# A change to a kernel

A Trainium2 kernel in raw Bass. Each change is traced through the code before it is run; then its result is given, and at the end why.

## The inputs

From the reference program:

~~~python
kernel_name = 'mk_adaln_ffn_d1_seqx_r4_611d1b'
_drawn_inputs = setup_inputs
def setup_inputs(seed: int=0):
    np.random.seed(seed)
    _w = jnp.asarray
    def _rec_inputs():
        import jax
        import jax.numpy as jnp
        _rk = jax.random.key(seed)
        x = -7.109e-05 + 0.9999 * jax.random.normal(jax.random.fold_in(_rk, 1), (64, 64, 1024), jnp.float32)
        _lenS = 64 - jax.random.randint(jax.random.fold_in(_rk, 7), (64,), 0, max(1, 64 // 4) + 1, jnp.int32)
        _lenS2 = 64 - jax.random.randint(jax.random.fold_in(_rk, 8), (64,), 0, max(1, 64 // 4) + 1, jnp.int32)
        itok_B_0_15 = jax.random.randint(jax.random.fold_in(_rk, 11), (64,), 0, 16, jnp.int32)
        return (x, itok_B_0_15)
    x, itok_B_0_15 = _rec_inputs()
    def _L0_cond_setup():
        import jax, jax.numpy as jnp
        import numpy as np
        NUM_CONDITIONS = 16
        IN_CH = 64
        OUT_CH = 64
        B = 64
        T = 1024
        key = jax.random.key(seed)
        k_x, k_w, k_c = jax.random.split(key, 3)
        x = jax.random.normal(k_x, (B, IN_CH, T), dtype=jnp.float32)
        bound = float(np.sqrt(6.0 / IN_CH))
        weights = jax.random.uniform(k_w, (NUM_CONDITIONS, IN_CH, OUT_CH), dtype=jnp.float32, minval=-bound, maxval=bound)
        condition = jax.random.randint(k_c, (B,), 0, NUM_CONDITIONS, dtype=jnp.int64)
        return {'x': x, 'weights': weights, 'condition': condition}
    _L0_cond_all = _L0_cond_setup()
    _L0_cond_in = {k: v for k, v in _L0_cond_all.items() if k in ('weights',)}
    del _L0_cond_all
    def _L0_ffn_setup():
        import jax, jax.numpy as jnp
        import numpy as np
        TOP_K = 2
        key = jax.random.key(seed)
        k0, k1, k2 = jax.random.split(key, 3)
        B, S, D, H, E = (4, 512, 1024, 1024, 8)
        sc = 1.0 / np.sqrt(D).astype(np.float32)
        x = jax.random.normal(k0, (B, S, D), dtype=jnp.float32)
        W_gate = jax.random.normal(k1, (D, E), dtype=jnp.float32) * sc
        b_gate = jnp.zeros((E,), dtype=jnp.float32)
        W_e = jax.random.normal(k2, (E, D, H), dtype=jnp.float32) * sc
        b_e = jnp.zeros((E, H), dtype=jnp.float32)
        return {'x': x, 'W_gate': W_gate, 'b_gate': b_gate, 'W_e': W_e, 'b_e': b_e}
    _L0_ffn_all = _L0_ffn_setup()
    _L0_ffn_in = {k: v for k, v in _L0_ffn_all.items() if k in ('W_gate', 'b_gate', 'W_e', 'b_e')}
    del _L0_ffn_all
    return {'x': x, 'itok_B_0_15': itok_B_0_15, 'L0_cond_weights': _L0_cond_in['weights'], 'L0_ffn_W_gate': _L0_ffn_in['W_gate'], 'L0_ffn_b_gate': _L0_ffn_in['b_gate'], 'L0_ffn_W_e': _L0_ffn_in['W_e'], 'L0_ffn_b_e': _L0_ffn_in['b_e']}
def setup_inputs(seed=0):
    import zlib
    import numpy as np
    out = dict(_drawn_inputs(seed))
    spreads = {'L0_ffn_b_gate': (0.0, 0.1), 'L0_ffn_b_e': (0.0, 0.1)}
    factors = {}
    for name, (base, spread) in spreads.items():
        noise = np.random.default_rng([zlib.crc32(name.encode()), seed]).standard_normal(out[name].shape)
        drawn = base * np.exp(spread * noise) if base else spread * noise
        out[name] = jnp.asarray(drawn.astype(out[name].dtype))
    for name, factor in factors.items():
        out[name] = (out[name] * factor).astype(out[name].dtype)
    return out
~~~

## The kernel

This version passes the check below. Parts that the changes do not touch are left out, as marked.

~~~python
from contextlib import ExitStack
import numpy as np
import concourse.bass as bass
from concourse import mybir
from concourse.alu_op_type import AluOpType as ALU
P = 128
F32, F32R, BF16 = mybir.dt.float32, mybir.dt.float32r, mybir.dt.bfloat16
I32, U32 = mybir.dt.int32, mybir.dt.uint32
ACTF = mybir.ActivationFunctionType
AX = mybir.AxisListType
BANK = 512
class Chain:
    def __init__(self, eng, sem):
        self.eng, self.sem, self.n = eng, sem, 0
    def __call__(self, ins):
        self.n += 1
        ins.then_inc(self.sem, 1)
        self.eng.wait_ge(self.sem, self.n)
def build(nc, x, itok, cond_w, gate_w, gate_b, exp_w, exp_b, out, y_dram, table):
    B, C, D = x.shape
    NCOND = cond_w.shape[0]
    E, _, H = exp_w.shape
    TOK = B * C
    PAIR = P // C
    KD = D // P
    NH = H // BANK
    NTILE = TOK // P
# ... lines 28 to 38 stand in the diff
    DQ = D // Q
    WARM = 40
    LAND = 16 * 2 * G
    RAW = 4
    HALF = RAW * H
    SURE = 2 * TOK // P
# ... lines 45 to 48 left out
    slots_by = table.rearrange("(i c a) o -> i c (a o)", i=R, a=Q)
    w_rows = exp_w.rearrange("e (k p) h -> (e k p) h", p=P)
    with ExitStack() as ctx:
        def sb(name, shape, dt=F32):
            return ctx.enter_context(nc.sbuf_tensor(name, shape, dt))
        def pb(name, shape, dt=F32):
            return ctx.enter_context(nc.psum_tensor(name, shape, dt))
        def sem(name):
            return ctx.enter_context(nc.semaphore(name))
        w_hi = sb("w_hi", [P, 4 * HALF], F32R)
        w_lo = sb("w_lo", [P, 4 * HALF], F32R)
        ys = sb("ys", [P, G, D])
        raw = sb("raw", [P, RAW, H])
        rows = sb("rows", [P, G, D])
        a_hi = sb("a_hi", [P, 2, D], F32R)
        a_lo = sb("a_lo", [P, 2, D], F32R)
        bias = sb("bias", [P, 2 * H])
# ... lines 66 to 69 left out
        first = sb("first", [P, EARLY], U32)
        first_to = sb("first_to", [P, EARLY], U32)
        behind = sb("behind", [P, EARLY])
        part_q = sb("part_q", [P, 1])
        part_n = sb("part_n", [P, 1])
        ident = sb("ident", [P, P])
        tile_e = sb("tile_e", [1, NL], I32)
# ... lines 77 to 104 stand in the diff
        cw = raw[:, 3, :].rearrange("p (n c) -> p n c", n=NCOND)
        bd = raw[:, 2, 0:G * P].rearrange("p (g c) -> p g c", g=G)
        ones_f = raw[:, 2, G * P:G * P + P]
        before = raw[:, 2, G * P + P:G * P + P + P // 2].bitcast(BF16)
        ones = raw[:, 2, G * P + P + P // 2:G * P + 2 * P].bitcast(BF16)
# ... lines 110 to 115 stand in the diff
            at = used[0]
            used[0] += n
            return words[0:parts, at:at + n]
        L = word(G * E).rearrange("p (g e) -> p g e", g=G)
        L2 = word(G * E).rearrange("p (g e) -> p g e", g=G)
        eq = word(G * E).rearrange("p (g e) -> p g e", g=G)
        oh = word(2 * G * E).rearrange("p (r g e) -> p r g e", r=2, g=G)
# ... lines 123 to 129 stand in the diff
        LT = words[0:2 * E, used[0]:used[0] + G * P]
        ge = ge_at.rearrange("p (t e) -> p t e", t=NL)
        assert used[0] - B + max(NL * (E - 1), B + G * P) <= COLS * Q
        lines = idx_row[:, :].bitcast(F32)
        sums = lines[0:1, 0:2 * NL].rearrange("p (r t) -> p r t", r=2)
        it_f = lines[0:1, 2 * NL:3 * NL]
        it_i = lines[0:1, 0:NL].bitcast(I32)
        halves = ge_at[:, 0:NL]
        assert 3 * NL <= COLS
        psO = [pb(f"psO{i}", [P, D]) for i in range(2)]
        psT = pb("psT", [P, KD, P])
# ... lines 141 to 144 left out
        def gate_side(w, g, s=None):
            at = w[:, (g % 2) * (G * D) + 2 * HALF:(g % 2 + 1) * (G * D) + 2 * HALF]
            at = at.rearrange("p (k c) -> p k c", k=KD)
            return at if s is None else at[:, :, s * P:(s + 1) * P]
        s_xin = [sem(f"s_xin{i}") for i in range(G)]
        s_xout = [sem(f"s_xout{i}") for i in range(G)]
        s_yout = [sem(f"s_yout{i}") for i in range(G)]
        s_raw0 = [sem(f"s_raw0{i}") for i in range(RAW)]
# ... lines 153 to 159 stand in the diff
        s_fill, s_spare, s_const, s_clr, s_dve = sem("s_fill"), sem("s_spare"), sem("s_const"), sem("s_clr"), sem("s_dve")
        s_bd0, s_bd, s_y, s_yc = sem("s_bd0"), sem("s_bd"), sem("s_y"), sem("s_yc")
        s_t, s_thi, s_tc = sem("s_t"), sem("s_thi"), sem("s_tc")
        s_gw2, s_g, s_LT, s_u = sem("s_gw2"), sem("s_g"), sem("s_LT"), sem("s_u")
        s_mask, s_rank, s_rr, s_adr, s_sched = sem("s_mask"), sem("s_rank"), sem("s_rr"), sem("s_adr"), sem("s_sched")
        s_hi, s_split, s_bias = sem("s_hi"), sem("s_split"), sem("s_bias")
        s_un, s_to = sem("s_un"), sem("s_to")
        s_zt, s_ahi, s_alo, s_mm = sem("s_zt"), sem("s_ahi"), sem("s_alo"), sem("s_mm")
        s_bo, s_out, s_add = sem("s_bo"), sem("s_out"), sem("s_add")
        s_tab, s_idx, s_ixg, s_ixs, s_sp, s_step = (
            sem("s_tab"), sem("s_idx"), sem("s_ixg"), sem("s_ixs"), sem("s_sp"), sem("s_step"))
        STORES = range(1, NG - 1)
        left = [(0, 0), (0, 2)] + [(g, 0) for g in STORES] + [(NG - 1, 0), (NG - 1, 2)]
        assert 2 * len(left) + STORED * len(STORES) == NTILE
        SPLITS = {2: 0, 3: 2, 5: 4, 6: 6}
        def tile(i, c):
# ... lines 176 to 182 stand in the diff
                with eng.If(n > t):
                    do()
            return there
# ... lines 186 to 192 stand in the diff
                def load(n):
                    sp.dma_start(rows[:, n % G, :], x_rows[n * P:(n + 1) * P, :]).then_inc(s_xin[n % G], 16)
                def store(g, s):
                    sp.wait_ge(s_xin[s], g * 16 + 16)
                    n = g * G + s
                    sp.dma_start(out[n * P:(n + 1) * P, :], rows[:, s, :]).then_inc(s_xout[s], 16)
                def turn(g):
                    for s in range(G):
                        if g in STORES and s < STORED:
                            store(g, G - STORED + s)
                        sp.wait_ge(s_y, g * G + s + 1)
                        if g in STORES and s >= G - STORED:
                            sp.wait_ge(s_xout[s], (g - STORES[0] + 1) * 16)
# ... lines 206 to 212 left out
                def copy(c):
                    g, s = left[c]
                    if c >= 2:
                        sp.wait_ge(s_copy[c % 2], c // 2 * 16)
                    at = slice((g * G + s) * P, (g * G + s + 2) * P)
                    sp.dma_start(out[at, :], x_rows[at, :]).then_inc(s_copy[c % 2], 16)
                sp.dma_start(cond, itok).then_inc(s_cw, 16)
                for i in range(PAIR):
                    sp.dma_start(cw[C * i:C * (i + 1), :, :], cond_w.rearrange("n c d -> c n d")).then_inc(s_cw, 16)
                for s in range(G):
                    load(s)
                    if s == 0:
                        sp.dma_start(gb[:, :], gate_b.partition_broadcast(P)).then_inc(s_gb, 16)
                for g in range(NG - 1):
                    turn(g)
# ... lines 228 to 243 stand in the diff
                        sp.wait_ge(s_split, KD + k - RAW + 1)
                    load_chunk(1, k)
                with sp.Fori(2, E, 1) as e:
                    for k in range(KD):
                        sp.wait_ge(s_split, e * KD + (k - RAW + 1))
                        sp.sem_inc(s_sp, 1)
                        load_chunk(e, k)
                    sp.wait_ge(s_split, e * KD + 1)
                    sp.sem_inc(s_sp, 1)
                    load_bias(e)
                sp.wait_ge(s_bias, 16 * E)
            @block.gpsimd
            def _(pool):
# ... lines 257 to 274 left out
                def load_first(k):
# ... lines 276 to 279 left out
                    if k >= RAW:
                        pool.wait_ge(s_split, k - RAW + 1)
                    pool.dma_start(chunk[k % RAW], w_rows[k * P:(k + 1) * P, :]).then_inc(s_raw0[k % RAW], 16)
                def route(g):
                    pool.wait_ge(s_adr, g + 1)
                    for r in range(2):
                        for s in range(G):
                            n = g * G + s
                            pool.indirect_dma_start(
                                out=table, out_offset=bass.IndirectOffsetOnAxis(ap=adr[:, g, r, s:s + 1], axis=0),
                                in_=toks[:, n:n + 1], in_offset=None).then_inc(s_sc[g], 16)
                def early(t):
                    pool.wait_ge(s_first[max(0, t - 2)], 16 * Q)
                    upto = max(t + 2, NG - 4)
                    if t == 0:
                        pool.wait_ge(s_spare, 32)
# ... lines 296 to 306 stand in the diff
                    slot = m % 2
                    c = pool.value_load(tile_c[0:1, bass.ds(n, 1)], min_val=0, max_val=COLS - 1)
                    nc.gpsimd.tensor_copy(idx_g[:, slot:slot + 1, :], idx_all[:, bass.ds(c, 1), :]).then_inc(s_ixg, 1)
                    pool.wait_ge(s_ixg, n - (EARLY - 1))
                    pool.sem_inc(s_step, 1)
                    for a in range(Q):
                        pool.indirect_dma_start(
                            out=rows[:, slot, a * DQ:(a + 1) * DQ], out_offset=None, in_=y_parts,
                            in_offset=bass.IndirectOffsetOnAxis(ap=idx_g[:, slot, a:a + 1], axis=0)
                            ).then_inc(s_yg[slot], 16)
                def regather(t):
                    pool.wait_ge(s_zt, t[0] - (EARLY + 1))
                    gather(t)
                def scatter_early(t):
# ... lines 321 to 327 stand in the diff
                def scatter(t):
                    n, half, m = t
                    pool.wait_ge(s_add, n * 16)
                    c = pool.value_load(tile_c[0:1, bass.ds(n, 1)], min_val=0, max_val=COLS - 1)
                    nc.gpsimd.tensor_copy(idx_s[:, m:m + 1], idx_row[:, bass.ds(c, 1)]).then_inc(s_ixs, 1)
                    pool.wait_ge(s_ixs, n - (EARLY - 1))
                    pool.wait_ge(s_out, n + 1)
                    pool.sem_inc(s_step, 1)
                    pool.indirect_dma_start(
                        out=out, out_offset=bass.IndirectOffsetOnAxis(ap=idx_s[:, m:m + 1], axis=0),
                        in_=o_sb[m], in_offset=None, compute_op=ALU.add).then_inc(s_add, 16)
                for k in range(RAW):
                    load_first(k)
                route(0)
                route(1)
                for k in range(RAW, KD):
# ... lines 344 to 385 stand in the diff
                pool.wait_ge(s_add, pool.value_load(tiles_n[0:1, 0:1], min_val=SURE, max_val=NT) * 16)
            @block.tensor
            def _(pe):
                def product(n):
# ... lines 390 to 394 left out
                    for h in range(D // BANK):
                        last = nc.tensor.matmul(psO[s % 2][:, h * BANK:(h + 1) * BANK], bd[:, s, :],
                                                rows[:, s, h * BANK:(h + 1) * BANK], start=True, stop=True)
                    last.then_inc(s_y, 1)
                def transposes(n):
                    at = place(n)
                    if n < NTILE:
                        pe.wait_ge(s_yc, n + 1)
                    else:
                        pe.wait_ge(s_un, n - NTILE + 1)
                    for k in range(KD):
                        b = k // (KD // 2)
                        if at and k % (KD // 2) == 0:
                            pe.wait_ge(s_tc, (at - 1) * 2 + b + 1)
                        s = n % G if n < NTILE else n % 2
                        last = nc.tensor.transpose(psT[:, k, :], ys[:, s, k * P:(k + 1) * P], ident[:, :])
                        if k % (KD // 2) == KD // 2 - 1:
                            last.then_inc(s_t, 1)
                def gate(g, part):
                    if part == 0:
                        if g:
                            pe.wait_ge(s_LT, g)
                        pe.wait_ge(s_tc, (place(g * G + G - 1) + 1) * 2)
                    for k in range(part * (KD // 2), (part + 1) * (KD // 2)):
                        nc.tensor.matmul(psG[0:2 * E, :], wg2[:, k, :], gate_side(w_hi, g)[:, k, :],
                                         start=(k == 0), stop=False, skip_group_check=True)
                        last = nc.tensor.matmul(psG[0:E, :], wg2[:, k, 0:E], gate_side(w_lo, g)[:, k, :],
                                                start=False, stop=(k == KD - 1), skip_group_check=True)
                    if part == 1:
                        last.then_inc(s_g, 1)
                def unstack(g):
# ... lines 426 to 428 left out
                    for s in range(G):
                        at = sums_at.start + s * E
                        last = nc.tensor.matmul(psR[:, at:at + E], LT[:, s * P:(s + 1) * P], stack[:, :],
                                                start=True, stop=True)
                    last.then_inc(s_u, 1)
                def ranks(g):
# ... lines 435 to 437 left out
                    last = nc.tensor.matmul(psR[:, ranks_at], ones, seen[:, 0:G, :].rearrange("p g e -> p (g e)"),
                                            start=False, stop=True)
                    if g in FLOOR or g == NG - 1:
                        last = nc.tensor.matmul(psR[:, total_at], ones, seen[:, G, :], start=True, stop=True)
                    last.then_inc(s_rank, 1)
                def products(t, e, slot, hooks={}):
                    n, half, m = t
                    p = m % 2
                    for k in range(KD):
# ... lines 447 to 450 left out
                        for a, ws in ((a_hi, (w_hi, w_lo)), (a_lo, (w_hi,))):
                            for w in ws:
                                for h in range(NH):
                                    last = nc.tensor.matmul(
# ... lines 455 to 459 left out
                def early_products(t, hooks={}):
# ... lines 461 to 465 left out
                    pe.wait_ge(s_split, RAW)
                    products(tile(0, t), 0, 0, hooks)
                def all_products(t):
                    n, half, m = t
                    e = pe.value_load(tile_e[0:1, bass.ds(n, 1)], min_val=0, max_val=E - 1)
                    slot = pe.snap((e % 2) * (2 * HALF))
                    pe.wait_ge(s_alo, n - (EARLY - 1))
                    pe.wait_ge(s_split, e * KD + RAW)
                    pe.wait_ge(s_bo, n - 1)
                    products(t, e, slot)
                def turn(g):
                    for s in range(G):
# ... lines 478 to 486 stand in the diff
                        if s == 0 and g > 1:
# ... lines 488 to 493 stand in the diff
                product(0)
                product(1)
                transposes(0)
                pe.wait_ge(s_gw2, 1)
                for g in range(NG):
                    turn(g)
# ... lines 500 to 506 stand in the diff
                    early_products(t - 1)
# ... lines 508 to 520 stand in the diff
                    for kh in range(2):
                        act.dma_start(wg[kp * R:(kp + 1) * R, :, :].rearrange("p (q h) e -> p h q e", h=2)[:, kh],
                                      gate_w.rearrange("(h k q j) e -> k h j q e", h=2, k=Q, q=Q)[kp][kh]
# ... lines 524 to 531 left out
                def diagonal(s):
                    for i in range(PAIR):
                        c = act.snap(regs[s * PAIR + i], min_val=0, max_val=NCOND - 1)
                        at = slice(C * i, C * (i + 1))
                        nc.scalar.copy(bd[at, s, C * i:C * (i + 1)],
                                       cw[at, bass.ds(c, 1), :].rearrange("p o c -> p (o c)")).then_inc(s_bd, 1)
                def high(n):
                    g = n // G
                    if n < NTILE and g >= 2:
                        act.wait_ge(s_g, g - 1)
                    if n >= NTILE + 2:
                        act.wait_ge(s_mm, n - NTILE - 1)
                    for b in range(2):
                        act.wait_ge(s_t, place(n) * 2 + b + 1)
                        ks = slice(b * (KD // 2), (b + 1) * (KD // 2))
                        to = gate_side(w_hi, g, n % G) if n < NTILE else \
                            a_hi[:, n % 2, :].rearrange("p (k c) -> p k c", k=KD)
                        nc.scalar.copy(to[:, ks, :], psT[:, ks, :]).then_inc(s_thi, 1)
                def logits_out(g):
                    act.wait_ge(s_g, g + 1)
                    nc.scalar.copy(LT, psG[0:2 * E, :]).then_inc(s_LT, 1)
                def split_first(k):
                    act.wait_ge(s_raw0[k % RAW], (k // RAW + 1) * 16)
                    nc.scalar.copy(w_hi[:, k * H:(k + 1) * H], chunk[k % RAW]).then_inc(s_hi, 1)
                def split_hi(h):
                    for k in range(RAW):
                        at = ((h + 2) % 4) * HALF + k * H
                        act.wait_ge(s_raw[k], h * 16 + 16)
                        nc.scalar.copy(w_hi[:, bass.ds(at, H)], raw[:, k, :]).then_inc(s_hi, 1)
                def unfold(t):
# ... lines 562 to 573 stand in the diff
                    for s in range(G):
                        n = g * G + s
                        act.wait_ge(s_y, n + 1)
                        if g:
                            act.wait_ge(s_yout[s], g * 16)
# ... lines 579 to 584 stand in the diff
                        act.dma_start(y_dram[P + n * P:P + (n + 1) * P, :], ys[:, s, :]).then_inc(s_yout[s], 16)
                        if s == G - 1 and g:
                            logits_out(g - 1)
                        if g < NG - 1:
# ... lines 589 to 596 stand in the diff
                                      allow_slow_non_contiguous=True).then_inc(s_first[c - 2], 16)
                def relu(t):
                    n, half, m = t
                    act.wait_ge(s_bo, n + 1)
                    nc.scalar.activation(o_sb[m], o_sb[m], ACTF.Relu, scale=0.5).then_inc(s_out, 1)
                def parts(t):
                    n, half, m = t
                    act.wait_ge(s_zt, n - (EARLY - 1))
                    act.wait_ge(s_mm, n - 1)
                    nc.scalar.copy(a_hi[:, m % 2, :], ys[:, m % 2, :]).then_inc(s_ahi, 1)
                conditions(0)
                for s in range(G):
# ... lines 609 to 639 stand in the diff
                    with act.While(lambda: act.snap(reg) < target):
                        split_hi(act.snap(reg))
                        act.reg_add(reg, reg, 1)
                def needed(n):
                    e = act.value_load(tile_e[0:1, bass.ds(n, 1)], min_val=0, max_val=E - 1)
                    split_to(act.snap(e * 2))
                def ahead(n):
                    to = act.value_load(tile_s[0:1, bass.ds(n, 1)], min_val=0, max_val=2 * E)
# ... lines 648 to 650 left out
                def step(i, c, run):
                    v = i * 4 + c
                    run(v, lambda: parts(tile(i, c)))
# ... lines 654 to 666 stand in the diff
                own = Chain(dve, s_dve)
                V = nc.vector
# ... lines 669 to 677 left out
                dve.wait_ge(s_gw, 2 * Q * 16)
# ... lines 679 to 684 left out
                def low(n):
                    g = n // G
                    if n >= NTILE + 2:
                        dve.wait_ge(s_mm, n - NTILE - 1)
                    for b in range(2):
                        ks = slice(b * (KD // 2), (b + 1) * (KD // 2))
                        dve.wait_ge(s_thi, place(n) * 2 + b + 1)
                        if n < NTILE:
                            to, part = gate_side(w_lo, g, n % G), gate_side(w_hi, g, n % G)
                        else:
                            to = a_lo[:, n % 2, :].rearrange("p (k c) -> p k c", k=KD)
                            part = a_hi[:, n % 2, :].rearrange("p (k c) -> p k c", k=KD)
                        V.tensor_tensor(to[:, ks, :], psT[:, ks, :], part[:, ks, :], ALU.subtract).then_inc(s_tc, 1)
# ... lines 698 to 701 left out
                def split_lo(h):
                    for k in range(RAW):
                        at = ((h + 2) % 4) * HALF + k * H
# ... lines 705 to 711 left out
                def choose(g, r):
                    src = (L, L2)[r]
# ... lines 714 to 727 left out
                def slots(g):
# ... lines 729 to 745 left out
                    if g in FLOOR:
# ... lines 747 to 749 left out
                        own(V.tensor_tensor(seen[:, G, 0:1], seen[:, G, 0:1], short_i[:, :], ALU.add))
                def turn(g):
# ... lines 752 to 760 stand in the diff
                    logits(g - 1)
                    choose(g - 1, 0)
                    if g < NG - 1:
                        low(g * G + G)
# ... lines 765 to 794 left out
                def to_out(to, src, empty):
                    own(V.tensor_scalar(empty, src, float(P), float(TOK + P), ALU.is_lt, ALU.mult))
                    own(V.scalar_tensor_tensor(to, src, -float(P), empty, ALU.add, ALU.add))
                def finish(t, e):
                    n, half, m = t
# ... lines 800 to 803 left out
                def finish_early(t):
                    if t >= OS:
                        dve.wait_ge(s_add, (t - OS + 1) * 16)
                    elif t >= 2:
                        dve.wait_ge(s_yout[t], 16 * NG)
                    finish(tile(0, t), 0)
                def turn_rows(t):
                    n, half, m = t
                    p = m % 2
                    dve.wait_ge(s_yg[p], turns(t) * (Q * 16))
                    V.transpose(ys[:, p, :].rearrange("p (k a i) -> p k a i", k=KD, a=Q),
                                rows[:, p, :].rearrange("p (a k j) -> p k a j", k=KD, a=Q)).then_inc(s_zt, 1)
                def returned(t):
                    dve.wait_ge(s_alo, t[0] - (EARLY + 1))
                    turn_rows(t)
                def parts(t):
                    n, half, m = t
                    p = m % 2
                    dve.wait_ge(s_ahi, n - (EARLY - 1))
                    V.tensor_tensor(a_lo[:, p, :], ys[:, p, :], a_hi[:, p, :], ALU.subtract).then_inc(s_alo, 1)
                for n in range(G + 1):
                    low(n)
                dve.wait_ge(s_gb, 16)
# ... lines 827 to 835 stand in the diff
                choose(NG - 1, 1)
                masks()
                slots(NG - 1)
                schedule()
                finish_early(0)
# ... lines 841 to 849 stand in the diff
                    at = slice(q * R, (q + 1) * R)
                    own(V.tensor_copy(idx_row[at, :], idx_all[at, :, q]))
                dve.wait_ge(s_yout[OS - 1], 16 * NG)
# ... lines 853 to 863 stand in the diff
                    with dve.While(lambda: dve.snap(reg) < target):
                        split_lo(dve.snap(reg))
                        dve.reg_add(reg, reg, 1)
                def needed(n):
                    e = dve.value_load(tile_e[0:1, bass.ds(n, 1)], min_val=0, max_val=E - 1)
# ... lines 869 to 879 left out
                def step(i, c, run):
                    v = i * 4 + c
                    run(v, lambda: parts(tile(i, c)))
# ... lines 883 to 901 stand in the diff
    import numpy as _np
    import concourse.bacc as _bacc
# ... lines 904 to 917 left out
    y_dram = nc.dram_tensor("y_rows", (tokens + P, features), F32).ap()
    table = nc.dram_tensor("slot_table", (experts * tokens, 1), U32).ap()
# ... lines 920 to 922 left out
~~~

## The check

Each version is built for the chip and then run in the instruction-level simulator with its race detector on. The run must end, and the outputs must be finite and agree with the reference within bounds. A version can fail by a data race, a semaphore race, a deadlock, NaN or inf, wrong values, a read of memory that it has not written, or a refusal by the build. The simulator fills memory that was never written with NaN and refuses most reads of bytes that still belong to an earlier tile.

## Change 1, to the kernel above

~~~diff
--- before.py
+++ after.py
@@ -28,11 +28,11 @@
     G = 4
     NG = NTILE // G
     STORED = 2
-    EARLY = 5
-    FLOOR = {NG - 5: EARLY - 2, NG - 4: EARLY - 1, NG - 3: EARLY}
+    EARLY = 6
+    FLOOR = {NG - 5: EARLY - 3, NG - 4: EARLY - 2, NG - 3: EARLY - 1, NG - 2: EARLY}
     TPE = TOK // P
     NT = 2 * TOK // P + E - 1 + EARLY
-    NL = NT + 4
+    NL = NT + 7
     COLS = E * TPE
     Q = 4
     R = P // Q
@@ -77,28 +77,13 @@
         tile_s = sb("tile_s", [1, NL], I32)
         tile_c = sb("tile_c", [1, NL], I32)
         tiles_n = sb("tiles_n", [1, 1], I32)
-        gb = sb("gb", [P, E])
+        wg2 = sb("wg2", [P, KD, 2 * E], F32R)
         stack = sb("stack", [2 * E, E])
-        rev = sb("rev", [P, E])
-        rev_i = sb("rev_i", [P, E], I32)
         toks = sb("toks", [P, NTILE], U32)
-        top = sb("top", [P, G])
-        w12 = sb("w12", [P, 2, G])
         mask = sb("mask", [P, G, E], BF16)
         seen = sb("seen", [P, G + 1, E], BF16)
-        rank_f = sb("rank_f", [P, 2, G])
-        rank = sb("rank", [P, 2, G], I32)
-        rank_tile = sb("rank_tile", [P, 2, G], I32)
-        rank_row = sb("rank_row", [P, 2, G], I32)
-        col = sb("col", [P, 2, G])
         short = sb("short", [P, 1])
         short_i = sb("short_i", [P, 1], I32)
-        cnt_f = sb("cnt_f", [1, E])
-        cnt_i = sb("cnt_i", [1, E], I32)
-        ntile_i = sb("ntile_i", [1, E], I32)
-        ntile = sb("ntile", [1, E])
-        prefix = sb("prefix", [1, 2, 2 * E])
-        jump = sb("jump", [1, E])
         warm = sb("warm", [1, 2])
         turned = ys
         o_sb = [rows[:, 2, :], rows[:, 3, :], ys[:, 2, :], ys[:, 3, :]]
@@ -110,6 +95,27 @@
         spare = raw[0:R, 1, :].bitcast(U32)
         zero = bias[:, H:2 * H]
         chunk = [raw[:, 0, :], raw[:, 1, :], bias[:, 0:H], bias[:, H:2 * H]]
+        taken = [G * P + 2 * P]
+        def small(n):
+            at = taken[0]
+            taken[0] += n
+            return raw[:, 2, at:at + n]
+        gb = small(E)
+        rev = small(E)
+        rev_i = small(E).bitcast(I32)
+        top = small(G)
+        w12 = small(2 * G).rearrange("p (r s) -> p r s", r=2)
+        rank_f = small(2 * G).rearrange("p (r s) -> p r s", r=2)
+        rank = small(2 * G).bitcast(I32).rearrange("p (r s) -> p r s", r=2)
+        rank_tile = small(2 * G).bitcast(I32).rearrange("p (r s) -> p r s", r=2)
+        rank_row = small(2 * G).bitcast(I32).rearrange("p (r s) -> p r s", r=2)
+        col = small(2 * G).rearrange("p (r s) -> p r s", r=2)
+        cnt_f = small(E)[0:1]
+        cnt_i = small(E)[0:1].bitcast(I32)
+        ntile_i = small(E)[0:1].bitcast(I32)
+        ntile = small(E)[0:1]
+        prefix = small(4 * E)[0:1].rearrange("p (r e) -> p r e", r=2)
+        jump = small(E)[0:1]
         words = idx_all[:, :, :].rearrange("p c a -> p (c a)").bitcast(F32)
         used = [0]
         def word(n, parts=P):
@@ -123,7 +129,6 @@
         picked_at = word(2 * G * E)
         picked = picked_at.rearrange("p (r g e) -> p r g e", r=2, g=G)
         wg = picked_at.rearrange("p (k e) -> p k e", e=E)
-        wg2 = a_hi[:, 1, 0:2 * KD * E].rearrange("p (k e) -> p k e", e=2 * E)
         adr = word(NG * 2 * G).bitcast(U32).rearrange("p (g r s) -> p g r s", g=NG, r=2)
         ge_at = words[0:1, used[0]:used[0] + NL * (E - 1)]
         cond = word(B, parts=1).bitcast(I32)
@@ -153,7 +158,7 @@
         s_raw = [sem(f"s_raw{i}") for i in range(RAW)]
         s_copy = [sem(f"s_copy{i}") for i in range(2)]
         s_sc = [sem(f"s_sc{i}") for i in range(NG)]
-        s_first = [sem(f"s_first{i}") for i in range(3)]
+        s_first = [sem(f"s_first{i}") for i in range(4)]
         s_yx = [sem(f"s_yx{i}") for i in range(2)]
         s_yg = [sem(f"s_yg{i}") for i in range(2)]
         s_cw, s_gw, s_gb = sem("s_cw"), sem("s_gw"), sem("s_gb")
@@ -176,7 +181,7 @@
             return i * 4 + c, i * 2 + c // 2, c % 4
         def turns(t):
             n, half, m = t
-            return half - (1 if m % 2 else 2)
+            return half - (EARLY // 2 - 1)
         def guard(eng):
             n = eng.value_load(tiles_n[0:1, 0:1], min_val=SURE, max_val=NT)
             def there(t, do):
@@ -186,7 +191,9 @@
         def always(t, do):
             do()
         def place(n):
-            return {NTILE - 1: NTILE, NTILE: NTILE - 1}.get(n, n)
+            return {NTILE: NTILE - 2, NTILE - 2: NTILE - 1, NTILE + 1: NTILE, NTILE - 1: NTILE + 1}.get(n, n)
+        fetched = [raw[:, 0, :], raw[:, 1, :]] + [rows[:, t % 2, :] for t in range(2, EARLY)]
+        unfolded = [bias[:, 0:H], bias[:, H:2 * H]] + [ys[:, t % 2, :] for t in range(2, EARLY)]
         with nc.Block() as block:
             @block.sync
             def _(sp):
@@ -228,16 +235,21 @@
                 for g in range(NG - 4):
                     sp.wait_ge(s_sc[g], LAND)
                 for a in range(Q):
-                    sp.dma_start(first[a * R:(a + 1) * R, 0:EARLY - 2], slots_by[:, 0:EARLY - 2, a],
+                    sp.dma_start(first[a * R:(a + 1) * R, 0:EARLY - 3], slots_by[:, 0:EARLY - 3, a],
                                  allow_slow_non_contiguous=True).then_inc(s_first[0], 16)
-                sp.wait_ge(s_split, KD)
+                copy(0)
+                copy(1)
+                sp.wait_ge(s_t, 2 * (place(NTILE) + 1))
                 load_bias(0)
-                for c in range(len(left)):
+                for c in range(2, len(left)):
                     copy(c)
+                sp.wait_ge(s_t, 2 * (place(NTILE + 1) + 1))
                 sp.wait_ge(s_bias, 16)
                 load_bias(1)
+                sp.wait_ge(s_un, 2)
                 sp.wait_ge(s_y, NTILE)
                 sp.wait_ge(s_rank, NG)
+                sp.wait_ge(s_sched, 1)
                 sp.wait_ge(s_bd, NTILE * PAIR)
                 for k in range(KD):
                     if k >= RAW:
@@ -296,11 +308,13 @@
                     for s in range(G):
                         pool.wait_ge(s_yout[s], 16 * upto)
                     if t < 2:
-                        pool.wait_ge(s_y, NTILE - G + t + 1)
+                        pool.wait_ge(s_split, RAW + t + 1)
+                    elif t < 4:
+                        pool.wait_ge(s_y, NTILE - G + t - 1)
                     else:
                         pool.wait_ge(s_un, t - 1)
                     pool.indirect_dma_start(
-                        out=rows[:, t % 2, :], out_offset=None, in_=y_dram[0:P + upto * G * P, :],
+                        out=fetched[t], out_offset=None, in_=y_dram[0:P + upto * G * P, :],
                         in_offset=bass.IndirectOffsetOnAxis(ap=first[:, t:t + 1], axis=0)).then_inc(s_yx[t % 2], 16)
                 def gather(t):
                     n, half, m = t
@@ -321,7 +335,7 @@
                     if t:
                         pool.wait_ge(s_add, t * 16)
                     pool.wait_ge(s_out, t + 1)
-                    pool.wait_ge(s_to, 1 if t < EARLY - 2 else 2)
+                    pool.wait_ge(s_to, 1 if t < EARLY - 3 else 2)
                     pool.indirect_dma_start(
                         out=out, out_offset=bass.IndirectOffsetOnAxis(ap=first_to[:, t:t + 1], axis=0),
                         in_=o_sb[t % OS], in_offset=None, compute_op=ALU.add).then_inc(s_add, 16)
@@ -344,42 +358,38 @@
                     load_first(k)
                 route(2)
                 route(3)
-                route(4)
                 early(0)
                 early(1)
+                route(4)
+                early(2)
                 route(5)
-                early(2)
+                early(3)
                 route(6)
-                early(3)
+                early(4)
                 route(7)
-                early(4)
+                early(5)
                 for j in range(2):
                     pool.wait_ge(s_copy[j], (len(left) + 1 - j) // 2 * 16)
                 for s in range(G - STORED, G):
                     pool.wait_ge(s_xout[s], 16 * len(STORES))
                 scatter_early(0)
+                pool.wait_ge(s_idx, 1)
+                pool.wait_ge(s_un, EARLY - 1)
+                gather(tile(0, EARLY))
                 scatter_early(1)
-                pool.wait_ge(s_idx, 1)
-                for t in (EARLY, EARLY + 1):
-                    pool.wait_ge(s_un, t - 1)
-                    gather(tile(0, t))
-                scatter_early(2)
-                regather(tile(0, 7))
-                scatter_early(3)
-                regather(tile(0, 8))
-                scatter_early(4)
-                regather(tile(0, 9))
-                scatter(tile(0, 5))
-                regather(tile(0, 10))
-                scatter(tile(0, 6))
-                regather(tile(0, 11))
-                scatter(tile(0, 7))
+                pool.wait_ge(s_un, EARLY)
+                gather(tile(0, EARLY + 1))
+                for t in range(2, EARLY):
+                    scatter_early(t)
+                    regather(tile(0, t + 6))
+                scatter(tile(0, EARLY))
+                scatter(tile(0, EARLY + 1))
                 with pool.Fori(2, (SURE - 4) // 4, 1) as i:
                     for c in range(4):
                         regather(tile(i, c + 4))
                         scatter(tile(i, c))
                 there = guard(pool)
-                with pool.Fori((SURE - 4) // 4, NT // 4, 1) as i:
+                with pool.Fori((SURE - 4) // 4, (NT + 3) // 4, 1) as i:
                     for c in range(4):
                         there(i * 4 + c + 4, lambda: regather(tile(i, c + 4)))
                         there(i * 4 + c, lambda: scatter(tile(i, c)))
@@ -478,9 +488,7 @@
                         n = g * G + s
                         if n + 2 < NTILE:
                             product(n + 2)
-                        if n == NTILE - 2:
-                            transposes(NTILE)
-                        if n + 1 < NTILE:
+                        if n + 1 < NTILE - 2:
                             transposes(n + 1)
                         if s in (0, 1) and g:
                             gate(g - 1, s)
@@ -488,6 +496,9 @@
                             ranks(g - 2)
                         if s == 2 and g:
                             unstack(g - 1)
+                        if NTILE - 2 <= n + 1 < NTILE:
+                            transposes(n + 3)
+                            transposes(n + 1)
                 pe.wait_ge(s_const, 1)
                 for _ in range(WARM):
                     nc.tensor.matmul(psO[0][:, 0:P], ones, before, start=True, stop=True)
@@ -500,7 +511,6 @@
                 gate(NG - 1, 0)
                 gate(NG - 1, 1)
                 ranks(NG - 2)
-                transposes(NTILE + 1)
                 early_products(0, {1: lambda: unstack(NG - 1), 5: lambda: ranks(NG - 1)})
                 for t in range(2, EARLY):
                     transposes(NTILE + t)
@@ -508,13 +518,14 @@
                 early_products(EARLY - 1)
                 pe.wait_ge(s_sched, 1)
                 all_products(tile(0, EARLY))
-                with pe.Fori(1, SURE // 4 - 1, 1) as i:
+                all_products(tile(0, EARLY + 1))
+                with pe.Fori(2, SURE // 4, 1) as i:
                     for c in range(4):
-                        all_products(tile(i, c + 2))
+                        all_products(tile(i, c))
                 there = guard(pe)
-                with pe.Fori(SURE // 4 - 1, (NT + 2) // 4, 1) as i:
+                with pe.Fori(SURE // 4, (NT + 3) // 4, 1) as i:
                     for c in range(4):
-                        there(i * 4 + c + 2, lambda: all_products(tile(i, c + 2)))
+                        there(i * 4 + c, lambda: all_products(tile(i, c)))
             @block.scalar
             def _(act):
                 for kp in range(Q):
@@ -562,12 +573,14 @@
                     p = t % 2
                     act.wait_ge(s_yx[p], 16 * (t // 2 + 1))
                     if t < 2:
+                        act.wait_ge(s_split, KD)
+                    elif t < 4:
                         act.wait_ge(s_yout[p], 16 * NG)
-                        act.wait_ge(s_t, 2 * (NTILE - G + t + 1))
+                        act.wait_ge(s_t, 2 * (place(NTILE - G + p) + 1))
                     else:
                         act.wait_ge(s_t, 2 * (place(NTILE + t - 2) + 1))
-                    nc.scalar.copy(ys[:, p, :].rearrange("p (k q j) -> p k q j", q=Q, k=KD),
-                                   rows[:, p, :].rearrange("p (q k j) -> p k q j", q=Q, k=KD)).then_inc(s_un, 1)
+                    nc.scalar.copy(unfolded[t].rearrange("p (k q j) -> p k q j", q=Q, k=KD),
+                                   fetched[t].rearrange("p (q k j) -> p k q j", q=Q, k=KD)).then_inc(s_un, 1)
                 def turn(g):
                     if g < NG - 1:
                         conditions(g + 1)
@@ -579,6 +592,8 @@
                         nc.scalar.copy(ys[:, s, :].rearrange("p (q k j) -> p q k j", q=Q, k=KD),
                                        psO[s % 2][:, :].rearrange("p (k q j) -> p q k j", q=Q, k=KD)
                                        ).then_inc(s_yc, 1)
+                        if n == NTILE - 1:
+                            high(NTILE)
                         if n:
                             high(n - 1)
                         act.wait_ge(s_yc, n + 1)
@@ -589,8 +604,8 @@
                             diagonal(s)
                         if g in SPLITS and s in (1, 2):
                             split_first(SPLITS[g] + s - 1)
-                        if n == NTILE - 2:
-                            unfold(0)
+                        if n >= NTILE - 2:
+                            unfold(n - (NTILE - 2))
                 def read_first(c):
                     for a in range(Q):
                         act.dma_start(first[a * R:(a + 1) * R, c:c + 1], slots_by[:, c:c + 1, a],
@@ -609,31 +624,34 @@
                     diagonal(s)
                 for g in range(NG):
                     turn(g)
-                high(NTILE)
+                high(NTILE + 1)
                 high(NTILE - 1)
-                unfold(1)
                 logits_out(NG - 1)
-                high(NTILE + 1)
                 act.wait_ge(s_sc[4], LAND)
                 read_first(3)
                 unfold(2)
-                relu(tile(0, 0))
-                high(NTILE + 2)
                 act.wait_ge(s_sc[5], LAND)
                 read_first(4)
+                high(NTILE + 2)
+                relu(tile(0, 0))
                 unfold(3)
+                act.wait_ge(s_sc[6], LAND)
+                read_first(5)
+                high(NTILE + 3)
                 relu(tile(0, 1))
-                high(NTILE + 3)
+                unfold(4)
                 for g in range(NG):
                     act.wait_ge(s_sc[g], LAND)
                 act.wait_ge(s_sched, 1)
                 for q in range(Q):
                     act.dma_start(idx_all[q * R:(q + 1) * R, :, :].rearrange("p c a -> p (c a)"),
                                   slots_at).then_inc(s_tab, 16)
-                unfold(4)
+                high(NTILE + 4)
                 relu(tile(0, 2))
-                high(NTILE + 4)
+                unfold(5)
+                high(NTILE + 5)
                 relu(tile(0, 3))
+                relu(tile(0, 4))
                 reg = act.alloc_register("split_a")
                 act.reg_mov(reg, 0)
                 def split_to(target):
@@ -654,13 +672,14 @@
                     run(v - 1, lambda: (needed(v - 1), relu(tile(i, c - 1))))
                     run(v, lambda: ahead(v))
                 step(0, EARLY, always)
-                with act.Fori(1, SURE // 4 - 1, 1) as i:
+                step(0, EARLY + 1, always)
+                with act.Fori(2, SURE // 4 - 1, 1) as i:
                     for c in range(4):
-                        step(i, c + 2, always)
+                        step(i, c, always)
                 there = guard(act)
-                with act.Fori(SURE // 4 - 1, (NT + 2) // 4, 1) as i:
+                with act.Fori(SURE // 4 - 1, (NT + 4) // 4, 1) as i:
                     for c in range(4):
-                        step(i, c + 2, there)
+                        step(i, c, there)
                 split_to(2 * (E - 1))
             @block.vector
             def _(dve):
@@ -752,9 +771,11 @@
                     low(g * G + 1)
                     if g > 1:
                         slots(g - 2)
+                    if g == NG - 1:
+                        low(NTILE)
                     low(g * G + 2)
                     if g == NG - 1:
-                        low(NTILE)
+                        low(NTILE + 1)
                     low(g * G + 3)
                     if g in SPLITS:
                         split_first(SPLITS[g])
@@ -827,9 +848,8 @@
                 for g in range(1, NG):
                     turn(g)
                 slots(NG - 2)
-                low(NTILE + 1)
                 dve.wait_ge(s_first[0], 16 * Q)
-                to_out(first_to[:, 0:EARLY - 2], first[:, 0:EARLY - 2], behind[:, 0:EARLY - 2])
+                to_out(first_to[:, 0:EARLY - 3], first[:, 0:EARLY - 3], behind[:, 0:EARLY - 3])
                 dve.sem_inc(s_to, 1)
                 logits(NG - 1)
                 choose(NG - 1, 0)
@@ -841,9 +861,11 @@
                 low(NTILE + 2)
                 finish_early(1)
                 low(NTILE + 3)
+                finish_early(2)
+                low(NTILE + 4)
                 for c in range(3, EARLY):
                     dve.wait_ge(s_first[c - 2], 16 * Q)
-                to_out(first_to[:, EARLY - 2:EARLY], first[:, EARLY - 2:EARLY], behind[:, EARLY - 2:EARLY])
+                to_out(first_to[:, EARLY - 3:EARLY], first[:, EARLY - 3:EARLY], behind[:, EARLY - 3:EARLY])
                 dve.sem_inc(s_to, 1)
                 dve.wait_ge(s_tab, Q * 16)
                 for q in range(Q):
@@ -853,11 +875,10 @@
                 to_out(idx_row[:, :], idx_row[:, :], o_sb[OS - 1][:, 0:COLS])
                 own(V.tensor_scalar(idx_all[:, :, :], idx_all[:, :, :], float(Q), part_q[:, :], ALU.mult, ALU.add))
                 dve.sem_inc(s_idx, 1)
-                finish_early(2)
-                low(NTILE + 4)
-                dve.wait_ge(s_yout[1], 16 * NG)
+                finish_early(3)
+                low(NTILE + 5)
                 turn_rows(tile(0, EARLY))
-                finish_early(3)
+                finish_early(4)
                 reg = dve.alloc_register("split_v")
                 dve.reg_mov(reg, 0)
                 def split_to(target):
@@ -883,19 +904,19 @@
                     run(v + 1, lambda: returned(tile(i, c + 1)))
                     run(v - 1, lambda: finish_last(tile(i, c - 1)))
                     run(v, lambda: ahead(v))
-                dve.wait_ge(s_yout[0], 16 * NG)
                 dve.wait_ge(s_g, NG)
                 parts(tile(0, EARLY))
                 turn_rows(tile(0, EARLY + 1))
                 finish_last(tile(0, EARLY - 1))
                 ahead(EARLY)
-                with dve.Fori(1, SURE // 4 - 1, 1) as i:
+                step(0, EARLY + 1, always)
+                with dve.Fori(2, SURE // 4 - 1, 1) as i:
                     for c in range(4):
-                        step(i, c + 2, always)
+                        step(i, c, always)
                 there = guard(dve)
-                with dve.Fori(SURE // 4 - 1, (NT + 2) // 4, 1) as i:
+                with dve.Fori(SURE // 4 - 1, (NT + 4) // 4, 1) as i:
                     for c in range(4):
-                        step(i, c + 2, there)
+                        step(i, c, there)
                 split_to(2 * (E - 1))
 _INS = ["x", "itok_B_0_15", "L0_cond_weights", "L0_ffn_W_gate", "L0_ffn_b_gate", "L0_ffn_W_e", "L0_ffn_b_e"]
 def kernel(**inputs):
~~~

### Trace

Step 1. The hunks in order, with B=64, C=64, D=H=1024, E=8: P=128, KD=8, NTILE=32, G=4, NG=8, SURE=64.
- Constants: EARLY 5 to 6, FLOOR {3:3, 4:4, 5:5, 6:6}, NT 76 to 77, NL 80 to 84.
- wg2 becomes its own tensor. gb, rev, top, w12, rank*, col, cnt*, ntile*, prefix and jump move to `small`, inside `raw[:, 2, :]`.
- wg2's view of a_hi is removed. s_first goes from 3 to 4 semaphores. `turns` becomes half-2. `place` is remapped. The lists `fetched` and `unfolded` are new.
- sync: waits before load_bias(0), load_bias(1) and the chunk loads; order of the copies.
- pool: waits and destination of early; scatter_early; order; loop bounds.
- PE: transposes(32) moves within turn(7) and (33) moves into it; all_products loops start at tile 8.
- ACT: source, destination and waits of unfold; placement of high; read_first(5); loops.
- DVE: placement of low; two to_out splits; finish_early(2..4); loops.

Step 2. Space in `small`. It starts at 512+256=768. The words are gb, rev, rev_i 24, top 4, six of 8 = 48, four of 8 = 32, prefix 32, jump 8: 148 in all, ending at 916, at most 1024. In `words`: 160+64+64+64=352, so used-B is 288, and 288+588=876 is within 1024. 3*NL=252 is within 256. All three bounds hold. SBUF: 592 bytes of small tensors leave, 512 arrive for wg2, plus a few dozen for longer rows; growth is negligible.

Step 3. Is `small` overwritten while live? The first-expert chunks use raw 0, raw 1 and the two bias halves, so raw 2 is first loaded by load_chunk(1, 2). That load follows `sp.wait_ge(s_sched, 1)`, newly added. The body of schedule() is left out; the choose, slots and schedule calls all precede it on DVE, so that line covers the moved names.

Step 4. Is early(0) into raw[:, 0] safe? That chunk last holds k=4, and `pool.wait_ge(s_split, RAW + t + 1)` gives 5; for t=1 it gives 6, matching k=5. unfold(0) and unfold(1) write bias[:, 0:H] and bias[:, H:2H], which held k=6 and k=7; `act.wait_ge(s_split, KD)` closes that. The destinations are free.

Step 5. Order in turn(7). PE at n=29 issues transposes(32), then (30); at n=30 it issues (33), then (31). place gives 32→30, 30→31, 33→32, 31→33, which agrees. ACT at n=30: copy, high(29), unfold(0). At n=31: copy, high(32), high(30), logits_out(6), unfold(1). Then high(33), high(31). DVE: low(29), low(32), low(30), low(33), low(31). Can this lock? transposes(32) needs s_un 1, given by ACT at n=30. That needs s_y 31, and product(30) was issued at n=28. unstack(6) comes between transposes(30) and transposes(33) and presumably needs LT, given after high(30), whose s_t 64 is already on its way. transposes(33) needs s_un 2, given at the end of ACT's n=31. No cycle appears.

Step 6. Who reads what unfold writes? unfold(0) now does `nc.scalar.copy(unfolded[t]...)` with `unfolded = [bias[:, 0:H], bias[:, H:2 * H]] + ...`. The consumer is transposes, and no hunk touches it: `s = n % G if n < NTILE else n % 2`, then `nc.tensor.transpose(psT[:, k, :], ys[:, s, k * P:(k + 1) * P], ident[:, :])`. For n=32 that is ys[:, 0, :], for n=33 ys[:, 1, :]. Before the change unfold(0) wrote exactly ys[:, 0, :]; now nothing puts the gathered rows there.

Step 7. What does ys[:, 0, :] hold when transposes(32) runs? The last writer is ACT's copy for n=28 (s=0), already ordered by transposes(28)'s `pe.wait_ge(s_yc, n + 1)`. So it holds y of tokens 28*128 to 28*128+127: written and finite. Slot 1 holds tile 29 for n=33.

Step 8. Does a later write collide with this wrong read? unfold(2) writes ys[:, 0, :] and waits on s_t only to 2*(28+1)=58, while transposes(32) finishes at s_t 62. On ACT, however, high(32) and high(33), waiting for s_t 62 and 66, stand before unfold(2). So the reads are complete, and no race arises. unfold(3) follows the same way. load_bias(0) over bias[:, 0:H] waits s_t 62, after s_un 1, so it is ordered with unfold(0)'s write; load_bias(1) waits s_t 66, after s_un 2.

Step 9. Consequence. a_hi and a_lo for tiles 0 and 1 hold the rows of y tiles 28 and 29. products(tile(0,0)) and (0,1) use them with expert 0, and scatter_early adds the results at first_to columns 0 and 1. Those name the first 256 tokens routed to expert 0, drawn from the early groups. Their expert-0 contribution is thus computed from unrelated tokens. With y of order one and relu of a full product scaled by 0.5, the error is as large as the term itself. Nothing later overwrites it, since the scatter accumulates. bias[:, 0:H] as gathered is never read.

Step 10. The later tiles. For t=2..5 `unfolded[t]` is ys[:, t%2], which agrees with transposes. early(2) into rows[:, 0] waits s_y 29, so product(28) is done; early(4) waits s_un 3. Columns: early(3), (4), (5) wait s_first[1], [2], [3], filled by read_first(3), (4), (5). FLOOR for groups 3..6 matches upto 4..7.

Step 11. The steady part. gather(6) into rows[:, 0] waits s_un 5, and (7) waits s_un 6. turns(6) and turns(7) are 3-2=1, hence s_yg 64 each, which four gathers of 16 give. turn_rows(6) writes ys[:, 0] after low(37), whose s_thi implies that transposes(36) and (37) are done. finish_early(4) needs s_add 16 from scatter_early(0), which needs s_out 1, from relu of tile 0 well before. Pool's last trip i=19 reaches tile 83, inside NL=84. No hang or overrun is found.

Step 12. Weighing. The certain fault is the stale source in transposes(32) and (33): ordered, initialised, finite and on every schedule. No build refusal, race or hang was found ahead of it. Hidden lines could hide another fault, but the printed transpose line alone decides the values. The run is forecast to end with 256 token rows wrong.

Verdict before the run: it gives wrong values (chance of passing: 4 in 100).

### Result

The version failed with a semaphore race.

~~~text
SemaphoreRace: Activation (I-5794) waits for semaphore $134 s_yx0 >= 16, which can be met by Pool (I-458) (incremented it to 16) and also by Pool (I-501) (incremented it to 32): on hardware the wait may pass after either.
~~~

## Trying a fix

The message says that unfold(0)'s wait on Activation, `s_yx0 >= 16`, can pass on Pool's early(0), reaching 16, or its early(2), reaching 32. Both use `s_yx[t % 2]`. Formerly early(2) waited `s_un` 1, after unfold(0); the change's `elif t < 4` leaves only `s_y` 29, which product(28) gives and which orders early(2) after neither that wait nor early(0)'s completion. early(3) has the same slip on `s_yx1`. A repair can supply either order; having Pool wait for the earlier gather's 16 does so, covers both tiles and keeps them ahead of the unfolds. Step 6's separate fault is mended too: transposes(32) and (33) must read `unfolded`, the bias halves, instead of stale `ys`.

~~~diff
--- before.py
+++ after.py
@@ -311,4 +311,5 @@
                         pool.wait_ge(s_split, RAW + t + 1)
                     elif t < 4:
+                        pool.wait_ge(s_yx[t % 2], 16)
                         pool.wait_ge(s_y, NTILE - G + t - 1)
                     else:
@@ -417,6 +418,6 @@
                         if at and k % (KD // 2) == 0:
                             pe.wait_ge(s_tc, (at - 1) * 2 + b + 1)
-                        s = n % G if n < NTILE else n % 2
-                        last = nc.tensor.transpose(psT[:, k, :], ys[:, s, k * P:(k + 1) * P], ident[:, :])
+                        src = ys[:, n % G, :] if n < NTILE else unfolded[n - NTILE]
+                        last = nc.tensor.transpose(psT[:, k, :], src[:, k * P:(k + 1) * P], ident[:, :])
                         if k % (KD // 2) == KD // 2 - 1:
                             last.then_inc(s_t, 1)
~~~

Each second gather now follows the first one's full count, so its increment cannot stand in for it. The new wait cannot lock, since early(0) and early(1) are issued before it. The transposes read the bias halves after `s_un` 1 and 2, and load_bias waits `s_t` 62 and 66, past those reads. tiles 2 to 5 keep their `ys` slots. The remaining risk is a further ordering fault in left-out lines. Chance of passing: 77 in 100.

The patched version passed the check.

The run confirms that the patched version passes the check; it was not run on a chip. The new wait cures the race, giving up the overlap of early(0) with early(2). By the printed waits, restoring `s_un` 1 in front of early(2) would also order it; that was not run. "early(3) has the same slip" is false: it waits for `s_first[1]`, raised by `read_first(3)` after unfold(1), so it is not "ahead of the unfolds". So the added wait is needed for early(2) alone. early(2) also still waits for `s_first[0]` and `s_yout`, but neither orders it after unfold(0)'s wait or after early(0)'s completion. No run tested the transpose hunk alone.

## Why change 1 failed

For a wait for at least a count, an increment that it does not count but that can stand in for one it counts must be ordered after the wait or after the increments it counts. Before change 1, `pool.wait_ge(s_un, t - 1)` gave the first order. The Trainium skill's DMA page supports the rule for a chip: with two DMAs in flight on one semaphore, early completions of the second fill the count. unfold(0) could then copy stale words from `raw[:, 0, :]`. This harm is inferred; no run on a chip shows it.

The trace in hindsight. The forecast named the wrong failure: no step visited `s_yx`. Step 10 took up early(2), but checked only its destination: "early(2) into rows[:, 0] waits s_y 29, so product(28) is done". It treated the replaced wait as guarding bytes alone and never asked what the old s_un >= 1 had ordered. Listing the increments of `s_yx[0]` (t = 0, 2, 4) against the waits (16, 32, 48) shows that on it only early(4) still waited for the preceding unfold. Pool's order early(0), early(1), route(4), early(2) contained no wait on early(0)'s completion either. Step 12's statement that no race was found therefore rested on an unchecked semaphore.

Steps 6 to 9 hold by the printed code: `transposes` still read `ys[:, s, ...]` for tiles 32 and 33, while unfold wrote the bias halves. The patched version changes exactly this, with `unfolded[n - NTILE]`. That second fault would give wrong values, but the message reports the semaphore race, and no run shows the wrong values alone.

To carry over. When a change removes or replaces a wait in front of a DMA, list every increment and wait of the DMA's completion semaphore as well. The old wait may also have kept that DMA's increment behind an earlier wait on the same semaphore, or behind the increments which that wait counts; one of the two orders has to remain as long as the DMA shares that semaphore and the wait does not count its increment. Here the buffer of early(2) did not even move: `fetched[2]` is still `rows[:, 0, :]`.
